# A change to a kernel

A Trainium2 kernel in raw Bass. Each change is traced through the code before it is run; then its result is given, and at the end why.

## The inputs

From the reference program:

~~~python
kernel_name = 'mk_perceiver_d2_seqx_r4_71cb23'
~~~

The reference program's inputs, by name, type and shape:

~~~text
x: float32 [2, 256, 256]
ctx_512: float32 [2, 4096, 128]
L0_xattn_Wq: float32 [256, 256]
L0_xattn_Wkv: float32 [512, 128]
L0_xattn_Wo: float32 [256, 256]
L0_attn_conv_w: float32 [256, 1, 4]
L0_attn_conv_b: float32 [256]
L0_attn_A: float32 [256, 16]
L0_attn_Bp_w: float32 [16, 256]
L0_attn_Bp_b: float32 [16]
L0_attn_Cp_w: float32 [16, 256]
L0_attn_Cp_b: float32 [16]
L0_attn_D: float32 [256]
L0_attn_gate_w: float32 [256, 256]
L0_attn_gate_b: float32 [256]
L0_attn_out_w: float32 [256, 256]
L0_attn_out_b: float32 [256]
L0_attn_ln_g: float32 [256]
L0_attn_ln_b: float32 [256]
L0_ffn_w_freq_real: float32 [256, 256]
L0_ffn_w_freq_imag: float32 [256, 256]
L0_ffn_bias: float32 [256]
L1_xattn_Wq: float32 [256, 256]
L1_xattn_bq: float32 [256]
L1_xattn_Wk: float32 [128, 256]
L1_xattn_bk: float32 [256]
L1_xattn_Wv: float32 [128, 256]
L1_xattn_bv: float32 [256]
L1_attn_wq: float32 [256, 256]
L1_attn_bq: float32 [256]
L1_attn_wk: float32 [256, 256]
L1_attn_bk: float32 [256]
L1_attn_wv: float32 [256, 256]
L1_attn_bv: float32 [256]
L1_attn_wo: float32 [256, 256]
L1_attn_bo: float32 [256]
L1_ffn_W1: float32 [8, 1024, 256]
L1_ffn_W2: float32 [8, 256, 1024]
L1_ffn_Wr: float32 [8, 256]
~~~

## The kernel

This version passes the check below. Parts that the changes do not touch are left out, as marked.

~~~python
from contextlib import ExitStack
import numpy as np
import concourse.bass as bass
from concourse import mybir
F32 = mybir.dt.float32
F32R = mybir.dt.float32r
U32 = mybir.dt.uint32
ALU = mybir.AluOpType
ACT = mybir.ActivationFunctionType
AX = mybir.AxisListType
P = 128
B, L, D = 2, 256, 256
T = B * L
NT = T // P
QT = L // P
KF = D // P
S, LAT = 4096, 128
H, DH = 16, 16
SCALE = DH ** -0.5
EPS = 1e-5
NST, TAPS = 16, 4
E, F = 8, 1024
FT = F // P
TOPU = 5
HU = H * TOPU
GH = 4
NG = B * H // GH
KT = S // P
CK = 1024
NC = S // CK
PK = 512
NPC = B * S // PK
RB = 3 * DH
RS = 2 * RB
VW = GH * (DH + 1)
UNITS = 32
MAX_STEPS = 27
TURN_STEP = 29
PRING = 4
ARENA = 11936
TURNS = {0: 1, 1: 2, 3: 3, 4: 4, 5: 5, 6: 6}
KST, VST = 16 * 2, 16
LOADQ, LOADK = 16 * 6, 16 * 3
VECS = ("L0_attn_conv_b", "L0_attn_D", "L0_attn_gate_b", "L1_xattn_bq", "L1_xattn_bk", "L1_attn_bq", "L1_attn_bk")
PACK = (("L0_attn_gate_w", D), ("L0_attn_out_w", D), ("L0_attn_Bp_w", NST), ("L0_attn_Cp_w", NST), ("L0_attn_Bp_w", NST),
        ("L0_attn_Cp_w", NST), ("L1_xattn_Wq", D), ("L1_xattn_Wk", LAT), ("L1_attn_wq", D), ("L1_attn_wk", D),
        ("L1_attn_wv", D), ("L1_attn_wo", D), ("L1_ffn_Wr", E), ("L0_attn_conv_w", TAPS), ("L0_attn_A", NST))
AS_IS = ("L1_xattn_Wq", "L0_attn_conv_w", "L0_attn_A")
ROWS = ("L0_attn_out_b", "L0_attn_ln_g", "L0_attn_ln_b", "L0_ffn_bias", "L1_xattn_bv", "L1_attn_bv", "L1_attn_bo",
        "L1_attn_bq")
def perceiver(nc, a):
    ctx = ExitStack()
    with ctx:
        def sb(name, shape, dt=F32):
            return ctx.enter_context(nc.sbuf_tensor(name, shape, dt))
        def sem(name):
            return ctx.enter_context(nc.semaphore(name))
        ps = ctx.enter_context(nc.psum_tensor("ps", [P, 8, 512], F32))
        def f32(v):
            return v.bitcast(F32)
        k_stack = sb("k_stack", [P, 2, 2, S], F32R)
        qm_stack = sb("qm_stack", [P, 2, 2, 2 * L], F32R)
        qe_stack = sb("qe_stack", [P, 2, 2, 2 * L], F32R)
        k_hi = sb("k_hi", [P, 2, 2, PK], F32R)
        k_lo = sb("k_lo", [P, 2, 2, PK], F32R)
        xn_hi = sb("xn_hi", [P, KF, T], F32R)[:, :, :]
        xn_lo = sb("xn_lo", [P, KF, T], F32R)[:, :, :]
        nm_t = sb("nm", [P, 8], F32R)
        ident_r = sb("ident_r", [P, P], F32R)
        bc_hl = sb("bc_hl", [64, T], F32R)
        sel_n = sb("sel_n", [64, 2 * NST], F32R)
        nm4 = sb("nm4", [1, L], F32R)
        ones_r = sb("ones_r", [1, P], F32R)
        q_hi = k_stack[:, 1, 0, 0:2 * T].rearrange("p (c t) -> p c t", c=2)
        q_lo = k_stack[:, 1, 0, 2 * T:4 * T].rearrange("p (c t) -> p c t", c=2)
        ident = sb("ident", [P, P])
        X = sb("X", [P, NT, D])
        xn = sb("xn", [P, NT, D])
        xnT = sb("xnT", [P, KF, T])
        stats = sb("stats", [P, NT, 6])
        mv = sb("mv", [P, NT, 2])
        minus_half = sb("minus_half", [P, NT])
        rstd = sb("rstd", [P, NT])
        w_a = sb("w_a", [P, KF, D])
        w_kv = sb("w_kv", [P, 2 * D])
        w_o = sb("w_o", [P, NG // B, D])
        w_all = sb("w_all", [P, KF, sum(n for _, n in PACK)])
        col = [0]
        def packed(*names):
            n = sum(w for _, w in names)
            v = w_all[:, :, col[0]:col[0] + n]
            col[0] += n
            return v
        w_gate, w_out, bc_w, w_q1, w_k1 = (packed(*PACK[i:j]) for i, j in ((0, 1), (1, 2), (2, 6), (6, 7), (7, 8)))
        w5 = [packed(PACK[i]) for i in range(8, 12)]
        w_r, conv_w, a_log = (packed(PACK[i]) for i in range(12, 15))
        bc_b = sb("bc_b", [64, 1])
        vecs = sb("vecs", [P, len(VECS), KF])
        a_dec = sb("a_dec", [P, KF, NST])
# ... lines 100 to 107 left out
        def carve(*shape):
            n = int(np.prod(shape))
            v = arena[:, off[0]:off[0] + n]
            off[0] += n
            assert off[0] <= ARENA, off[0]
            names = "abcd"[:len(shape)]
            if len(shape) == 1:
                return v
            return v.rearrange("p (%s) -> p %s" % (" ".join(names), " ".join(names)),
                               **{c: s for c, s in zip(names[1:], shape[1:])})
        v_grp = carve(2, KT, VW)
        probs = carve(PRING, 512)
        o_raw = carve(NG + 1, L)
        cx = carve(2, PK)
        v_stage = carve(2, NG // B, PK // P, VW)
        mxp = carve(8, NC)
        k_full = o_raw[:, 0:NG, :].rearrange("p g l -> p (g l)").rearrange("p (r k f) -> p r k f", r=2, k=2)
        off[0] = 0
        dft = carve(5, KF, D)
        wf = carve(2, KF, D)
        uf = carve(2, KF, D)
        assert off[0] <= 2 * KT * VW + PRING * 512 + (NG + 1) * L
        off[0] = 2 * KT * VW + PRING * 512 + (NG + 1) * L
        o_sum = carve(2, L)
        o_n = carve(NG, L)
        head_ones_t = sb("head_ones", [P, P])
        head_ones = head_ones_t[:, :]
# ... lines 135 to 186 left out
        w1, w2 = (carve(KF, F), w1_1), (w2_0, w2_1)
        parts6 = k_stack[:, :, :, :].rearrange("p a b k -> p (a b k)")
        def part6(i, par, n):
            lo = (4 * par + i) * KF * F
            return parts6[:, lo:lo + KF * F].rearrange("p (a b) -> p a b", a=n)
        w1_hi, w1_lo = ([part6(i, par, KF) for par in range(2)] for i in (0, 1))
        w2_hi, w2_lo = ([part6(i, par, FT) for par in range(2)] for i in (2, 3))
        stage1 = [v[:, :, :, :].rearrange("p a b k -> p (a b) k") for v in (qm_stack, qe_stack, k_hi, k_lo)]
        h_hi = [stage1[ft // 4][:, ft % 4, :] for ft in range(FT)]
        h_lo = [stage1[2 + ft // 4][:, ft % 4, :] for ft in range(FT)]
# ... lines 197 to 214 left out
        def flat6(v):
            return v.rearrange("p a b -> p (a b)")
        umask3 = sb("umask3", [HU, H, TOPU])
        umask = sb("umask", [HU, 8])
# ... lines 219 to 221 left out
        qd = nc.dram_tensor("q_parts", [2, NG, GH * DH, L], F32, kind="Internal").ap()
        kd = nc.dram_tensor("k_parts", [2, NG, GH * DH, S], F32, kind="Internal").ap()
        vd = nc.dram_tensor("v_parts", [NG, P, KT, VW], F32, kind="Internal").ap()
        sems = {}
        def s(name):
            if name not in sems:
                sems[name] = ctx.enter_context(nc.semaphore(name))
            return sems[name]
        block = ctx.enter_context(nc.Block())
        def scaled_rows(v, n):
            return v.unsqueeze(1).to_broadcast([P, n, D])
        @block.sync
        def _(sp):
# ... lines 235 to 242 left out
            def store_parts(b, nb, n, par):
                sp.wait_ge(s("kl_done"), 2 * n + 2)
                for i, part in enumerate((k_hi, k_lo)):
                    sp.dma_start(kd[i, 4 * b:4 * b + 4, :, bass.ds(nb * PK, PK)].rearrange(
                        "(c g) r k -> (g r) c k", g=2), f32(part[:, par, :, :])).then_inc(s(f"k_out{par}"), 16)
                sp.wait_ge(s("v_done"), 2 * n + 2 + 2)
                sp.dma_start(vd[4 * b:4 * b + 4, :, bass.ds(nb * 4, 4), :].rearrange("g p k v -> p g k v"),
                             v_stage[:, par, :, :, :]).then_inc(s(f"v_out{par}"), 16)
            def load_q(buf, name, g, par):
                for ab in range(2):
                    for blk, hl in enumerate((0, 0, 1)):
                        r = blk * 2 * DH + ab * DH
                        src = qd[hl, bass.ds(g, 1)].rearrange("g (r a d) q -> d (g r) a q", a=2, d=DH)[:, :, ab, :]
                        sp.dma_start(f32(buf[r:r + DH, par, :, ab * L:(ab + 1) * L]), src).then_inc(s(f"{name}{par}"), 16)
            def load_k(g, par, c):
                for blk, hl in enumerate((0, 1, 0)):
                    src = kd[hl, bass.ds(g, 1), :, c * CK:(c + 1) * CK].rearrange("g (r d) k -> d (g r) k", d=2 * DH)
                    sp.dma_start(f32(k_stack[blk * 2 * DH:(blk + 1) * 2 * DH, par, :, c * CK:(c + 1) * CK]), src
                                 ).then_inc(s(f"ks_in{par}{c}"), 16)
            def load_v(g, par):
                sp.dma_start(v_grp[:, par, :, :], vd[bass.ds(g, 1)].rearrange("g p k v -> p (g k) v")
                             ).then_inc(s(f"vs_in{par}"), 16)
            def chunk_traffic(b, nb, par, last=False):
                n = b * NPC // B + nb
                if not last:
                    sp.wait_ge(s("kv_ready"), 4 * n + 4)
                    load_ctx(n + 2, par)
                store_parts(b, nb, n, par)
            for n in range(NPC):
# ... lines 272 to 280 left out
                elif n == 3:
                    sp.wait_ge(s("q_out"), 16 * 2 * B)
                    sp.wait_ge(s("q_zero"), 1)
                    load_q(qm_stack, "qm_in", 0, 0)
                if n in (3, 5, 7, 9):
# ... lines 286 to 289 left out
                elif n == 11:
                    for p2 in range(2):
                        sp.wait_ge(s(f"v_out{p2}"), VST * (NC + 1))
                    sp.wait_ge(s("dft_done"), 1)
                    sp.wait_ge(s("q_zero"), 2)
                    load_q(qe_stack, "qe_in", 0, 0)
                    load_v(0, 0)
                elif n == 12:
# ... lines 298 to 300 left out
            for c in range(2, NC):
                load_k(1, 1, c)
            load_q(qe_stack, "qe_in", 1, 1)
            load_v(1, 1)
            for par in range(2):
                sp.wait_ge(s(f"k_out{par}"), KST * (NPC // 2 + 1))
                sp.wait_ge(s(f"v_out{par}"), VST * (NPC // 2 + 1))
            with sp.Fori(0, NG // 2 - 1) as i:
                for par in range(2):
                    g = i * 2 + par
                    sp.wait_ge(s("mx_ready"), (g + 1) * UNITS)
                    load_q(qm_stack, "qm_in", g + 2, par)
                    for c in range(NC):
                        sp.wait_ge(s("s_ready"), 2 * KT * g + 2 * (KT // NC) * (c + 1))
                        load_k(g + 2, par, c)
                    load_q(qe_stack, "qe_in", g + 2, par)
                    sp.wait_ge(s("pv_done"), KT * (g + 1) + 2)
                    load_v(g + 2, par)
# ... lines 319 to 325 left out
            def load_w1(e, par):
                sp.dma_start(w1[par].unsqueeze(1), a["w1T"][bass.ds(e, 1)].rearrange("e (c p) f -> p e c f", p=P)
                             ).then_inc(s(f"w1_in{par}"), 16)
            def load_w2(e, par):
                sp.dma_start(w2[par].unsqueeze(1), a["w2T"][bass.ds(e, 1)].rearrange("e (c p) d -> p e c d", p=P)
                             ).then_inc(s(f"w2_in{par}"), 16)
# ... lines 332 to 350 left out
            def step(ins):
                steps[0] += 1
                ins.then_inc(s("pool_step"), 1)
                pool.wait_ge(s("pool_step"), steps[0])
            def rstd_of(k):
                pool.wait_ge(s("ln_var"), k + 1)
                pool.tensor_tensor(rstd[:, :], mv[:, :, 1], minus_half[:, :], ALU.pow).then_inc(s("ln_rstd"), 1)
            def onezero(view, conds, fill=0.0):
                step(pool.memset(view, 1.0))
                for op, base, pat, mul in conds:
                    step(pool.affine_select(out=view, in_=view, compare_op=op, fill=fill, base=base,
                                            pattern=pat, channel_multiplier=mul))
# ... lines 363 to 412 left out
            def w1_low(e, par):
                pool.wait_ge(s("w1_hi_ready"), e + 1)
                pool.tensor_tensor(flat6(w1_lo[par]), flat6(w1[par]), f32(flat6(w1_hi[par])), ALU.subtract
                                   ).then_inc(s("w1_split"), 1)
            def w2_low(e, par):
                pool.wait_ge(s("w2_hi_ready"), e + 1)
                pool.tensor_tensor(flat6(w2_lo[par]), flat6(w2[par]), f32(flat6(w2_hi[par])), ALU.subtract
                                   ).then_inc(s("w2_split"), 1)
# ... lines 421 to 436 left out
            w2_low(0, 0)
            w1_low(1, 1)
            w2_low(1, 1)
            with pool.Fori(1, E // 2) as i:
                for par in range(2):
                    w1_low(2 * i + par, par)
                    w2_low(2 * i + par, par)
        @block.scalar
        def _(act):
            act.sem_inc(s("v_done"), 2)
            act.sem_inc(s("k_copied"), 2)
            act.sem_inc(s("p_ready"), 2)
            act.sem_inc(s("o_evac"), 1)
            act.sem_inc(s("hs_ready"), 4)
            act.wait_ge(s("x_in"), 16)
            act.dma_start(wf[:, :, :, :], a["freqT"].rearrange("m (c p) n -> p m c n", p=P)).then_inc(s("dft_in"), 16)
            act.dma_start(dft[:, :, :, :], a["dft"].rearrange("m (c p) n -> p m c n", p=P)).then_inc(s("dft_in"), 16)
            def xnT_0(k):
                act.wait_ge(s("ln_tr"), TURNS[k])
                act.activation(xnT[:, 0, :], ps[:, 6, :], ACT.Copy).then_inc(s("lnT_a"), 1)
            def project_out(n, par, turn, more=True):
                act.wait_ge(s(f"k_out{par}"), KST * (turn + 1))
                for k in range(2):
                    act.wait_ge(s("kv_ready"), 4 * n + k + 1)
                    act.activation(k_hi[:, par, k, :], ps[:, 4 + k, :], ACT.Copy)
                    act.activation(k_full[:, par, k, :], ps[:, 4 + k, :], ACT.Copy).then_inc(s("k_copied"), 1)
                act.wait_ge(s(f"v_out{par}"), VST * (turn + 1))
                for k in range(2):
                    act.wait_ge(s("kv_ready"), 4 * n + k + 3)
                    for kk in range(2):
                        dst = v_stage[:, par, :, 2 * k + kk, :].rearrange("p g (j v) -> p g j v", v=DH + 1)
                        src = ps[:, 6 + k, kk * D:(kk + 1) * D].rearrange("p (g j v) -> p g j v", g=4, j=GH)
                        ins = act.activation(dst[:, :, :, 0:DH], src, ACT.Copy)
                    ins.then_inc(s("v_done"), 1)
                    if k == 1 and more:
                        act.dma_start(cx[:, par, :], a["ctxT"][:, bass.ds((n + 2) * PK, PK)]
                                      ).then_inc(s(f"cx_in{par}"), 16)
            act.wait_ge(s("v_ones"), 1)
            for n in range(2):
                project_out(n, n, 0)
            act.wait_ge(s("ln_tr"), 1)
            act.activation(xnT[:, 0, :], ps[:, 2, :], ACT.Copy).then_inc(s("lnT_a"), 1)
            for c in range(KF):
                act.wait_ge(s("q_ready"), c + 1)
                act.activation(q_hi[:, c, :], ps[:, c, :], ACT.Copy).then_inc(s("q_hi_ready"), 1)
            project_out(2, 0, 1)
            act.wait_ge(s("uf_ready"), 1)
            act.activation(uf[:, :, :, :].rearrange("p a b c -> p (a b c)"),
                           ps[:, 0:2, :].rearrange("p a b -> p (a b)"), ACT.Copy).then_inc(s("uf_done"), 1)
            project_out(3, 1, 1)
            with act.Fori(1, NPC // 4 - 1) as i:
                for u4 in range(4):
                    project_out(4 * i + u4, u4 % 2, 2 * i + u4 // 2)
            for n in range(NPC - 4, NPC):
                project_out(n, n % 2, n // 2, more=n + 2 < NPC)
            act.dma_start(w_all[:, :, :], a["packed"].rearrange("(c p) n -> p c n", p=P)).then_inc(s("w_in"), 16)
            act.dma_start(w_v1[:, :], a["wv1"]).then_inc(s("w_in"), 16)
            act.dma_start(bc_b[:, :], a["bc_b"]).then_inc(s("w_in"), 16)
            act.dma_start(vecs[:, :, :], a["vecs"]).then_inc(s("w_in"), 16)
            act.dma_start(rows[:, :, :], a["rows"].unsqueeze(0).to_broadcast([P, len(ROWS), D])
                          ).then_inc(s("w_in"), 16)
            def exp_pass(g, par):
                for st in range(KT):
                    for bk in range(2):
                        act.wait_ge(s("s_ready"), 2 * KT * g + 2 * st + bk + 1)
                        act.wait_ge(s("pv_done"), KT * g + st + 1)
                        act.activation(probs[:, (2 * st + bk) % PRING, :], ps[:, 4 + bk, :], ACT.Exp,
                                       scale=SCALE).then_inc(s("p_ready"), 1)
                    if st == 2:
                        act.wait_ge(s("pv_done"), KT * g + 2)
                        act.activation(o_raw[:, bass.ds(g, 1), :], ps[:, 7 - par, 0:L].unsqueeze(1),
                                       ACT.Copy).then_inc(s("o_evac"), 1)
            act.wait_ge(s("kl_done"), 2 * NPC)
            act.wait_ge(s("pv_zero"), 1)
            with act.Fori(0, NG // 2 - 1) as i:
                for par in range(2):
                    exp_pass(2 * i + par, par)
            for par in range(2):
                exp_pass(NG - 2 + par, par)
            act.wait_ge(s("pv_done"), KT * NG + 2)
            act.activation(o_raw[:, NG, :], ps[:, 7, 0:L], ACT.Copy).then_inc(s("o_evac"), 1)
            act.wait_ge(s("w_in"), 16 * 5)
            act.activation(a_dec[:, :, :], a_log[:, :, :], ACT.Exp).then_inc(s("act_step"), 1)
            act.wait_ge(s("act_step"), 1)
            act.activation(a_dec[:, :, :], a_dec[:, :, :], ACT.Exp, scale=-1.0).then_inc(s("a_dec_ready"), 1)
            xnT_0(1)
            for c in range(KF):
                act.wait_ge(s("conv_ready"), c + 1)
                act.activation(u[:, c, :], conv[:, c, :], ACT.Silu).then_inc(s("u_ready"), 1)
            for c in range(KF):
                act.wait_ge(s("gate_mm"), c + 1)
                act.activation(gate[:, c, :], ps[:, c, :], ACT.Silu, bias=vecs[:, GB, c:c + 1]
                               ).then_inc(s("gate_ready"), 1)
            for n in range(NST):
                act.wait_ge(s("c_ready"), n + 1)
                if n >= 2:
                    act.wait_ge(s("hc_ready"), 2 * (n - 1))
                act.activation(c_bc[:, n % 2, :], ps[:, 2 + n % 2, :], ACT.Copy).then_inc(s("c_bc_ready"), 1)
            xnT_0(3)
            def w1_high(e, par, i):
                act.wait_ge(s(f"w1_in{par}"), 16 * (i + 1))
                act.activation(flat6(w1_hi[par]), flat6(w1[par]), ACT.Copy).then_inc(s("w1_hi_ready"), 1)
            def w2_high(e, par, i):
                act.wait_ge(s(f"w2_in{par}"), 16 * (i + 1))
                act.activation(flat6(w2_hi[par]), flat6(w2[par]), ACT.Copy).then_inc(s("w2_hi_ready"), 1)
            xnT_0(4)
            for c in range(KF):
                act.wait_ge(s("q1_mm"), c + 1)
                act.activation(q1T[:, c, :], ps[:, c, :], ACT.Identity, bias=vecs[:, BQ1, c:c + 1]
                               ).then_inc(s("q1_ready"), 1)
            for b in range(B):
                for un in range(8):
                    k = b * 8 + un
                    act.wait_ge(s("s4_ready"), k + 1)
                    if k >= 2:
                        act.wait_ge(s("av4_done"), k - 1)
                        act.wait_ge(s("p4_summed"), k - 1)
                    act.activation(p4[:, k % 2, :], ps[:, 4 + 2 * (k % 2):6 + 2 * (k % 2), :].rearrange(
                        "p a b -> p (a b)"), ACT.Exp).then_inc(s("p4_ready"), 1)
            xnT_0(5)
            for c in range(KF):
                act.wait_ge(s("qk5_mm"), c + 1)
                ins = act.activation(qT5[:, c, :], ps[:, c, :], ACT.Identity, bias=vecs[:, BQ5, c:c + 1])
            ins.then_inc(s("q5_ready"), 1)
            for c in range(KF):
                act.wait_ge(s("qk5_mm"), c + 3)
                ins = act.activation(kT5[:, c, :], ps[:, 2 + c, :], ACT.Identity, bias=vecs[:, BK5, c:c + 1])
            ins.then_inc(s("k5_ready"), 1)
            w1_high(0, 0, 0)
            for b in range(B):
                act.wait_ge(s("ss5_ready"), b + 1)
                act.wait_ge(s("nm5_ready"), b + 1)
                act.activation(p5[0:HU, b, :], ps[0:HU, 2 + b, 0:L], ACT.Exp, scale=SCALE, bias=c5[0:HU, b, 0:1],
                               accum_out=sum5[0:HU, b:b + 1]).then_inc(s("p5_ready"), 1)
            xnT_0(6)
            w2_high(0, 0, 0)
            act.wait_ge(s("r_ready"), 1)
            act.activation(p6.rearrange("p a b -> p (a b)"), r6.rearrange("p a b -> p (a b)"), ACT.Exp
                           ).then_inc(s("r_exp"), 1)
            def expert(e, between):
                for ft in range(FT):
                    act.wait_ge(s("hm_ready"), FT * e + ft + 1)
                    act.wait_ge(s("h_split"), FT * e + ft + 1)
                    act.activation(h_f[:, ft % 4, :], ps[:, ft % 4, :], ACT.Silu).then_inc(s("hs_ready"), 1)
                    if ft in between:
                        between[ft]()
            def w2_next(e, par, i):
                act.wait_ge(s("y_ready"), e)
                w2_high(e + 1, 1 - par, i)
# ... lines 586 to 593 left out
        def _(pe):
            def mm(out, lhsT, rhs, start=True, stop=True):
                return pe.matmul(out, lhsT, rhs, start=start, stop=stop, skip_group_check=True)
            pe.sem_inc(s("pv_done"), 2)
            def transpose_xn(k, bank=6):
                pe.wait_ge(s("ln_xn"), TURNS[k])
                for c in range(KF):
                    for j in range(NT):
                        ins = pe.transpose(ps[:, bank + c, j * P:(j + 1) * P], xn[:, j, c * P:(c + 1) * P], ident[:, :])
                ins.then_inc(s("ln_tr"), 1)
                pe.wait_ge(s("lnT_a"), TURNS[k])
                pe.wait_ge(s("lnT_d"), TURNS[k])
            def project(par, i, m):
                n = 2 * i + par
                if m == 0:
                    pe.wait_ge(s(f"cx_in{par}"), 16 * (i + 1))
                if m < 2:
                    pe.wait_ge(s("k_copied"), 2 * n + m + 1)
                    ins = mm(ps[:, 4 + m, :], w_kv[:, m * P:(m + 1) * P], cx[:, par, :])
                else:
                    pe.wait_ge(s("v_done"), 2 * n + m - 1)
                    for kk in range(2):
                        t = 2 * (m - 2) + kk
                        ins = mm(ps[:, 4 + m, kk * D:(kk + 1) * D], cx[:, par, t * P:(t + 1) * P], w_kv[:, D:2 * D])
                ins.then_inc(s("kv_ready"), 1)
            pe.wait_ge(s("wkv_in"), 16)
            for n in range(2):
                for m in range(4):
                    project(n, 0, m)
            pe.wait_ge(s("pool_step"), 3)
            transpose_xn(0, 2)
            pe.wait_ge(s("w0_in"), 16)
            for m in range(KF):
                for c in range(KF):
                    ins = mm(ps[:, m, :], w_a[:, c, m * P:(m + 1) * P], xnT[:, c, :], c == 0, c == KF - 1)
                ins.then_inc(s("q_ready"), 1)
            for m in range(4):
                project(0, 1, m)
            pe.wait_ge(s("dft_in"), 32)
            pe.wait_ge(s("q_hi_ready"), KF)
            pe.wait_ge(s("q_lo_ready"), KF)
            terms = (((0, 0), (1, 2)), ((0, 1), (1, 0)))
            for r in range(2):
                for m in range(KF):
                    n = 0
                    for wi, ti in terms[r]:
                        for c in range(KF):
                            ins = mm(ps[:, r, m * D:(m + 1) * D], wf[:, wi, c, m * P:(m + 1) * P], dft[:, ti, c, :],
                                     n == 0, n == 3)
                            n += 1
            ins.then_inc(s("uf_ready"), 1)
            for m in range(4):
                project(1, 1, m)
            pe.wait_ge(s("uf_done"), 1)
            for m in range(KF):
                n = 0
                for r in range(2):
                    for c in range(KF):
                        ins = mm(ps[:, 2, m * D:(m + 1) * D], dft[:, 3 + r, c, m * P:(m + 1) * P], uf[:, r, c, :],
                                 n == 0, n == 3)
                        n += 1
            ins.then_inc(s("m_mm"), 1)
            def max_half(g, par, k):
                un, hf = k // 2, k % 2
                c, j, qt = un // 8, (un % 8) // 2, un % 2
                if k == 0:
                    pe.wait_ge(s(f"qm_in{par}"), LOADQ * grp(g, par))
                if k % 16 == 0:
                    pe.wait_ge(s(f"ks_in{par}{c}"), LOADK * grp(g, par))
                if k == 0 and not (isinstance(g, int) and g == 0):
                    pe.wait_ge(s("nm_row"), g)
                if hf == 0:
                    pe.wait_ge(s("mx_used"), UNITS * g + un + 1)
                q0 = (j % 2) * L + qt * P
                k0 = c * CK + hf * 512
                ins = mm(ps[:, 2 * (un % 2) + hf, :], qm_stack[0:RS, par, j // 2, q0:q0 + P],
                         k_stack[0:RS, par, j // 2, k0:k0 + 512])
                if hf == 1:
                    ins.then_inc(s("mx_ready"), 1)
            def grp(g, par):
                if isinstance(g, int):
                    return g // 2 + 1
                return loads[0]
            loads = [None]
            def max_turn(g):
                pe.wait_ge(s("nm_ready"), g + 1)
                for c in range(8):
                    ins = mm(ps[0:1, c // 4, (c % 4) * P:(c % 4 + 1) * P], nm_t[:, c:c + 1], ident_r[:, :])
                ins.then_inc(s("nmt_ready"), 1)
            def scores(g, par, st, bk):
                if st == 0 and bk == 0:
                    pe.wait_ge(s(f"qe_in{par}"), LOADQ * grp(g, par))
                    pe.wait_ge(s("nm_row"), (g + 1))
                pe.wait_ge(s("p_ready"), 2 * KT * g + 2 * st + bk + 1)
                for ab in range(2):
                    ins = mm(ps[:, 4 + bk, ab * L:(ab + 1) * L],
                             k_stack[0:RS + 1, par, bk, st * P:(st + 1) * P],
                             qe_stack[0:RS + 1, par, bk, ab * L:(ab + 1) * L])
                ins.then_inc(s("s_ready"), 1)
            def values(g, par, st):
                if st == 0:
                    pe.wait_ge(s(f"vs_in{par}"), 16 * grp(g, par))
                    pe.wait_ge(s("o_evac"), g + 1)
                pe.wait_ge(s("p_ready"), 2 * KT * g + 2 * st + 4)
                for j in range(GH):
                    ins = mm(ps[32 * j:32 * j + DH + 1, 6 + par, 0:L],
                             v_grp[:, par, st, j * (DH + 1):(j + 1) * (DH + 1)],
                             probs[:, (2 * st + j // 2) % PRING, (j % 2) * L:(j % 2 + 1) * L], st == 0, st == KT - 1)
                ins.then_inc(s("pv_done"), 1)
            def halves_at(st, slot):
                return [k for k in range(2 * UNITS) if 3 * k * MAX_STEPS // (2 * UNITS) == 3 * st + slot]
            def group_pass(g, par, following, load_now, load_next):
                def max_part(st, slot):
                    if following:
                        loads[0] = load_next
                        for k in halves_at(st, slot):
                            max_half(g + 1, 1 - par, k)
                def scores_part(st, bk):
                    if st + 1 < KT:
                        loads[0] = load_now
                        scores(g, par, st + 1, bk)
                    elif following:
                        loads[0] = load_next
                        scores(g + 1, 1 - par, 0, bk)
                for st in range(KT):
                    scores_part(st, 0)
                    max_part(st, 0)
                    scores_part(st, 1)
                    max_part(st, 1)
                    if following and st == TURN_STEP:
                        max_turn(g + 1)
                    loads[0] = load_now
                    values(g, par, st)
                    max_part(st, 2)
            un = 0
            for n in range(4, NPC):
                for m in range(4):
                    project(n % 2, n // 2, m)
                    if n >= 5 and m >= 1 and un < UNITS:
                        if un == 0:
                            pe.wait_ge(s("m_ready"), 1)
                        max_half(0, 0, 2 * un)
                        max_half(0, 0, 2 * un + 1)
                        un += 1
            max_turn(0)
            pe.wait_ge(s("k_copied"), 2 * NPC + 2)
            pe.wait_ge(s("v_done"), 2 * NPC + 2)
            pe.wait_ge(s("pv_zero"), 1)
            pe.wait_ge(s("ones_rows"), 2)
            for bk in range(2):
                scores(0, 0, 0, bk)
            with pe.Fori(0, NG // 2 - 1) as i:
                group_pass(2 * i, 0, True, i + 1, i + 1)
                group_pass(2 * i + 1, 1, True, i + 1, i + 2)
            group_pass(NG - 2, 0, True, NG // 2, NG // 2)
            group_pass(NG - 1, 1, False, NG // 2, NG // 2)
            pe.wait_ge(s("o_evac"), NG + 2)
            pe.wait_ge(s("masks_ready"), 1)
            for g in range(NG):
                if g >= 2:
                    pe.wait_ge(s("o_norm"), g - 1)
                mm(ps[:, g % 2, 0:L], head_ones, o_raw[:, g + 1, :]).then_inc(s("o_sums"), 1)
            pe.wait_ge(s("wo_in"), 16 * GH)
            for j in range(NT):
                b = j // QT
                pe.wait_ge(s("o_norm"), 4 * (b + 1))
                for g in range(4):
                    ins = mm(ps[:, 2 + j // 2, (j % 2) * D:(j % 2 + 1) * D], o_n[:, 4 * b + g, (j % 2) * P:(j % 2 + 1) * P],
                             w_o[:, g, :], g == 0, g == 3)
            ins.then_inc(s("y1_ready"), 1)
            transpose_xn(1)
            pe.wait_ge(s("w_in"), 16 * 5)
            for m in range(KF):
                for c in range(KF):
                    ins = mm(ps[:, m, :], w_gate[:, c, m * P:(m + 1) * P], xnT[:, c, :], c == 0, c == KF - 1)
                ins.then_inc(s("gate_mm"), 1)
            pe.wait_ge(s("u_ready"), KF)
            for c in range(KF):
                ins = mm(ps[0:64, 2, :], bc_w[:, c, :], u[:, c, :], c == 0, c == KF - 1)
            ins.then_inc(s("bc_mm"), 1)
            pe.wait_ge(s("gate_ready"), KF)
            pe.wait_ge(s("bc_ready"), 1)
            def add_states(n):
                for c in range(KF):
                    k = KF * n + c
                    pe.wait_ge(s("hc_ready"), k + 1)
                    mm(ps[:, 4 + c, :], ident[:, :], hc[:, k % 4, :], n == 0, n == NST - 1).then_inc(s("hc_used"), 1)
            for n in range(NST):
                if n >= 2:
                    pe.wait_ge(s("b_used"), n - 1)
                mm(ps[:, n % 2, :], sel_n[:, n:n + 1].to_broadcast([64, P]), bc_hl[:, :]).then_inc(s("b_ready"), 1)
                if n >= 2:
# ... lines 786 to 818 left out
            for b in range(B):
                pe.wait_ge(s("c4_in"), 32 * (b + 1))
                for un in range(8):
                    k = b * 8 + un
                    qt, c = un // 4, un % 4
                    if k >= 2:
                        pe.wait_ge(s("mx4_used"), k - 1)
                    if b and un < 2:
                        pe.wait_ge(s("p4_ready"), 8 * b)
                    for hf in range(2):
# ... lines 829 to 836 left out
                def scores4(un):
                    k = b * 8 + un
                    if un >= 2:
                        pe.wait_ge(s("p4_ready"), k - 1)
                    for t in range(4):
                        kt = 4 * un + t
                        o = ps[:, 4 + 2 * (k % 2) + t // 2, (t % 2) * L:(t % 2 + 1) * L]
                        mm(o, ctxT[:, kt * P:(kt + 1) * P], qpT[:, b * L:(b + 1) * L], True, False)
                        ins = mm(o, ones_r[:, :], nm4[:, :], False, True)
                    ins.then_inc(s("s4_ready"), 1)
                def values4(un):
                    k = b * 8 + un
                    pe.wait_ge(s("p4_ready"), k + 1)
                    for t in range(4):
                        kt = 4 * un + t
                        ins = mm(ps[:, 0, 0:L], ctxN[:, kt, :], p4[:, k % 2, t * L:(t + 1) * L], kt == 0, kt == KT - 1)
                    ins.then_inc(s("av4_done"), 1)
# ... lines 854 to 945 left out
            with pe.Fori(0, E // 2) as i:
                for par in range(2):
# ... lines 948 to 959 left out
                    for ft in range(FT):
                        pe.wait_ge(s("h_split"), FT * e + ft + 1 + 4)
                        for j in range(NT):
                            n = 0
                            for v, w in ((h_hi, w2_hi), (h_hi, w2_lo), (h_lo, w2_hi)):
                                ins = mm(ps[:, 4 + j, 0:D], v[ft][:, j * P:(j + 1) * P], w[par][:, ft, :],
                                         ft == 0 and n == 0, ft == FT - 1 and n == 2)
                                n += 1
                    ins.then_inc(s("y_ready"), 1)
        @block.vector
        def _(dve):
            steps = [0]
            def step(ins):
                steps[0] += 1
                ins.then_inc(s("dve_step"), 1)
                dve.wait_ge(s("dve_step"), steps[0])
            dve.sem_inc(s("mx_used"), 2)
            dve.sem_inc(s("y_used"), NT)
            dve.sem_inc(s("h_split"), 4)
            def tiles(bank):
                return ps[:, bank:bank + 2, :].rearrange("p a (b d) -> p (a b) d", d=D)
            def layernorm(k, src, transposed=True):
                for j in range(NT):
                    ins = dve.bn_stats(stats[:, j, :], src[:, j, :])
                step(ins)
                for j in range(NT):
                    ins = dve.bn_aggr(mv[:, j, :], stats[:, j, :])
                step(ins)
                dve.tensor_scalar(mv[:, :, 1], mv[:, :, 1], EPS, None, ALU.add).then_inc(s("ln_var"), 1)
                dve.wait_ge(s("ln_rstd"), k + 1)
                for j in range(NT):
                    ins = dve.tensor_scalar(xn[:, j, :], src[:, j, :], mv[:, j, 0:1], rstd[:, j:j + 1],
                                            ALU.subtract, ALU.mult)
                if not transposed:
                    step(ins)
                    return
                ins.then_inc(s("ln_xn"), 1)
            def xnT_1(k):
                dve.wait_ge(s("ln_tr"), TURNS[k])
                dve.tensor_copy(xnT[:, 1, :], ps[:, 7, :]).then_inc(s("lnT_d"), 1)
            dve.memset(v_stage, 1.0).then_inc(s("v_ones"), 1)
            dve.wait_ge(s("x_in"), 16)
            layernorm(0, X)
            dve.memset(f32(qm_stack[:, :, :, :]), 0.0).then_inc(s("q_zero"), 1)
            dve.wait_ge(s("ln_tr"), 1)
            dve.tensor_copy(xnT[:, 1, :], ps[:, 3, :]).then_inc(s("lnT_d"), 1)
            for c in range(KF):
                dve.wait_ge(s("q_hi_ready"), c + 1)
                dve.tensor_tensor(q_lo[:, c, :], ps[:, c, :], f32(q_hi[:, c, :]), ALU.subtract
                                  ).then_inc(s("q_lo_ready"), 1)
            dve.memset(f32(qe_stack[:, :, :, :]), 0.0).then_inc(s("q_zero"), 1)
            dve.memset(w_o[:, :, :], 0.0).then_inc(s("wo_zero"), 1)
            dve.memset(f32(k_stack[RS:RS + 1, 0, :, :]), 1.0).then_inc(s("ones_rows"), 1)
            dve.wait_ge(s("q_out"), 16 * 2 * B)
            dve.memset(f32(k_stack[RS:RS + 1, 1, :, :]), 1.0).then_inc(s("ones_rows"), 1)
            dve.wait_ge(s("m_mm"), 1)
            dve.tensor_copy(m_dft[:, :, :].rearrange("p a b -> p (a b)"), ps[:, 2, :]).then_inc(s("m_ready"), 1)
            dve.wait_ge(s("m_ready"), 1)
            dve.sem_inc(s("dft_done"), 1)
            def max_pass(g, par):
                for un in range(UNITS):
                    c, j, qt = un // 8, (un % 8) // 2, un % 2
                    dve.wait_ge(s("mx_ready"), UNITS * g + un + 1)
                    dve.tensor_reduce(mxp[:, 2 * j + qt, c:c + 1],
                                      ps[:, 2 * (un % 2):2 * (un % 2) + 2, :].rearrange("p a b -> p (a b)"),
                                      AX.X, ALU.max).then_inc(s("mx_used"), 1)
                dve.wait_ge(s("mx_used"), UNITS * (g + 1) + 2)
                dve.tensor_reduce(nm_t[:, :], mxp, AX.X, ALU.max, negate=True).then_inc(s("nm_ready"), 1)
                dve.wait_ge(s("nmt_ready"), g + 1)
                dve.tensor_copy(qe_stack[RS:RS + 1, par, :, :], ps[0:1, 0:2, :]).then_inc(s("nm_row"), 1)
            dve.wait_ge(s("q_zero"), 2)
            max_pass(0, 0)
            dve.wait_ge(s("v_done"), 2 * NPC + 2)
            dve.memset(ps[:, 6:8, 0:L], 0.0).then_inc(s("pv_zero"), 1)
            with dve.Fori(0, NG // 2 - 1) as i:
                for par in range(2):
                    max_pass(2 * i + par + 1, 1 - par)
            max_pass(NG - 1, 1)
            for g in range(NG):
                dve.wait_ge(s("o_sums"), g + 1)
                step(dve.reciprocal(o_sum[:, g % 2, :], ps[:, g % 2, 0:L]))
                dve.tensor_tensor(o_n[:, g, :], o_raw[:, g + 1, :], o_sum[:, g % 2, :], ALU.mult
                                  ).then_inc(s("o_norm"), 1)
            dve.wait_ge(s("y1_ready"), 1)
            step(dve.tensor_tensor(X[:, :, :], X[:, :, :], tiles(2), ALU.add))
            layernorm(1, X)
            for c in range(KF):
                step(dve.memset(xpad[:, c, :, 0:TAPS - 1], 0.0))
            dve.wait_ge(s("ln_tr"), 2)
            xnT_1(1)
            dve.wait_ge(s("lnT_d"), 2)
            dve.wait_ge(s("lnT_a"), 2)
            dve.wait_ge(s("w_in"), 16 * 5)
            for c in range(KF):
                step(dve.tensor_copy(xpad[:, c, :, TAPS - 1:], xnT[:, c, :].rearrange("p (b l) -> p b l", b=B)))
                cv = conv[:, c, :].rearrange("p (b l) -> p b l", b=B)
                step(dve.tensor_scalar(cv, xpad[:, c, :, 0:L], conv_w[:, c, 0:1], vecs[:, CB, c:c + 1],
                                       ALU.mult, ALU.add))
                for t in range(1, TAPS):
                    ins = dve.scalar_tensor_tensor(cv, xpad[:, c, :, t:t + L], conv_w[:, c, t:t + 1], cv,
                                                   ALU.mult, ALU.add)
                    if t < TAPS - 1:
                        step(ins)
                ins.then_inc(s("conv_ready"), 1)
            dve.wait_ge(s("bc_mm"), 1)
            step(dve.tensor_scalar(bcf[0:64, :], ps[0:64, 2, :], bc_b[:, 0:1], None, ALU.add))
            step(dve.tensor_copy(bc_hl[:, :], bcf[0:64, :]))
            dve.tensor_tensor(bc_hl[32:64, :], bcf[32:64, :], f32(bc_hl[32:64, :]), ALU.subtract
                              ).then_inc(s("bc_ready"), 1)
            dve.wait_ge(s("u_ready"), KF)
            dve.wait_ge(s("a_dec_ready"), 1)
            k = 0
            for n in range(NST):
                dve.wait_ge(s("b_ready"), n + 1)
                if n >= 2:
                    dve.wait_ge(s("h_ready"), KF * (n - 1))
                for c in range(KF):
                    ins = dve.tensor_tensor(b_in[:, 2 * (n % 2) + c, :], u[:, c, :], ps[:, n % 2, :], ALU.mult)
                    if c == KF - 1:
                        ins.then_inc(s("b_used"), 1)
                dve.wait_ge(s("b_used"), n + 1)
                for c in range(KF):
                    if k >= 4:
                        dve.wait_ge(s("hc_ready"), k - 3)
                    for b in range(B):
                        ins = dve.tensor_tensor_scan(h_st[:, k % 4, b * L:(b + 1) * L],
                                                     a_dec[:, c, n:n + 1].to_broadcast([P, L]),
                                                     b_in[:, 2 * (n % 2) + c, b * L:(b + 1) * L], 0.0, ALU.mult, ALU.add)
                    ins.then_inc(s("h_ready"), 1)
                    k += 1
            dve.wait_ge(s("h_ready"), k)
# ... lines 1091 to 1104 left out
            def add_rows(i):
                step(dve.tensor_tensor(X[:, :, :], X[:, :, :], scaled_rows(rows[:, i, :], NT), ALU.add))
# ... lines 1107 to 1255 left out
_LAYOUT = {
# ... lines 1257 to 1266 left out
def dft_tables():
    k = np.arange(D)
    w = 2 * np.pi * ((k[:, None] * k[None, :]) % D) / D
    c, sn = np.cos(w), np.sin(w)
    return np.stack([c, sn, -sn, c / D, sn / D]).astype(np.float32)
def kernel(**inputs):
    import concourse.bacc as _bacc
# ... lines 1274 to 1288 left out
    for name, v in arrays.items():
        a[name[3:]] = nc.dram_tensor(name, v.shape, mybir.dt.from_np(v.dtype), kind="ExternalInput").ap()
    a["out"] = nc.dram_tensor("out", (T, D), F32, kind="ExternalOutput").ap()
    perceiver(nc, a)
    r = _run(nc, [arrays], core_ids=[0])
    return r.results[0]["out"].reshape(B, L, D)
~~~

## The check

Each version is built for the chip and then run in the instruction-level simulator with its race detector on. The run must end, and the outputs must be finite and agree with the reference within bounds. A version can fail by a data race, a semaphore race, a deadlock, NaN or inf, wrong values, a read of memory that it has not written, or a refusal by the build. The simulator fills memory that was never written with NaN and refuses most reads of bytes that still belong to an earlier tile.

## Change 1, to the kernel above

~~~diff
--- before.py
+++ after.py
@@ -34,8 +34,8 @@
 RS = 2 * RB
 VW = GH * (DH + 1)
 UNITS = 32
-MAX_STEPS = 27
-TURN_STEP = 29
+MAX_SLOTS = 84
+TURN_SLOT = 29, 1
 PRING = 4
 ARENA = 11936
 TURNS = {0: 1, 1: 2, 3: 3, 4: 4, 5: 5, 6: 6}
@@ -495,24 +495,31 @@
             act.dma_start(vecs[:, :, :], a["vecs"]).then_inc(s("w_in"), 16)
             act.dma_start(rows[:, :, :], a["rows"].unsqueeze(0).to_broadcast([P, len(ROWS), D])
                           ).then_inc(s("w_in"), 16)
-            def exp_pass(g, par):
+            def max_row(g, par):
+                act.wait_ge(s("nmt_ready"), g + 1)
+                act.activation(qe_stack[RS:RS + 1, par, 1, :], ps[0:1, 1, :], ACT.Copy).then_inc(s("nm_row_b"), 1)
+            def exp_pass(g, par, following=True):
                 for st in range(KT):
                     for bk in range(2):
                         act.wait_ge(s("s_ready"), 2 * KT * g + 2 * st + bk + 1)
                         act.wait_ge(s("pv_done"), KT * g + st + 1)
                         act.activation(probs[:, (2 * st + bk) % PRING, :], ps[:, 4 + bk, :], ACT.Exp,
                                        scale=SCALE).then_inc(s("p_ready"), 1)
+                    if st == TURN_SLOT[0] and following:
+                        max_row(g + 1, 1 - par)
                     if st == 2:
                         act.wait_ge(s("pv_done"), KT * g + 2)
                         act.activation(o_raw[:, bass.ds(g, 1), :], ps[:, 7 - par, 0:L].unsqueeze(1),
                                        ACT.Copy).then_inc(s("o_evac"), 1)
+            act.wait_ge(s("q_zero"), 2)
+            max_row(0, 0)
             act.wait_ge(s("kl_done"), 2 * NPC)
             act.wait_ge(s("pv_zero"), 1)
             with act.Fori(0, NG // 2 - 1) as i:
                 for par in range(2):
                     exp_pass(2 * i + par, par)
             for par in range(2):
-                exp_pass(NG - 2 + par, par)
+                exp_pass(NG - 2 + par, par, par == 0)
             act.wait_ge(s("pv_done"), KT * NG + 2)
             act.activation(o_raw[:, NG, :], ps[:, 7, 0:L], ACT.Copy).then_inc(s("o_evac"), 1)
             act.wait_ge(s("w_in"), 16 * 5)
@@ -662,6 +669,7 @@
                     pe.wait_ge(s(f"ks_in{par}{c}"), LOADK * grp(g, par))
                 if k == 0 and not (isinstance(g, int) and g == 0):
                     pe.wait_ge(s("nm_row"), g)
+                    pe.wait_ge(s("nm_row_b"), g)
                 if hf == 0:
                     pe.wait_ge(s("mx_used"), UNITS * g + un + 1)
                 q0 = (j % 2) * L + qt * P
@@ -685,11 +693,8 @@
                     pe.wait_ge(s(f"qe_in{par}"), LOADQ * grp(g, par))
                     pe.wait_ge(s("nm_row"), (g + 1))
                 pe.wait_ge(s("p_ready"), 2 * KT * g + 2 * st + bk + 1)
-                for ab in range(2):
-                    ins = mm(ps[:, 4 + bk, ab * L:(ab + 1) * L],
-                             k_stack[0:RS + 1, par, bk, st * P:(st + 1) * P],
-                             qe_stack[0:RS + 1, par, bk, ab * L:(ab + 1) * L])
-                ins.then_inc(s("s_ready"), 1)
+                mm(ps[:, 4 + bk, :], k_stack[0:RS + 1, par, bk, st * P:(st + 1) * P], qe_stack[0:RS + 1, par, bk, :]
+                   ).then_inc(s("s_ready"), 1)
             def values(g, par, st):
                 if st == 0:
                     pe.wait_ge(s(f"vs_in{par}"), 16 * grp(g, par))
@@ -701,13 +706,15 @@
                              probs[:, (2 * st + j // 2) % PRING, (j % 2) * L:(j % 2 + 1) * L], st == 0, st == KT - 1)
                 ins.then_inc(s("pv_done"), 1)
             def halves_at(st, slot):
-                return [k for k in range(2 * UNITS) if 3 * k * MAX_STEPS // (2 * UNITS) == 3 * st + slot]
+                return [k for k in range(2 * UNITS) if k * MAX_SLOTS // (2 * UNITS) == 3 * st + slot]
             def group_pass(g, par, following, load_now, load_next):
                 def max_part(st, slot):
                     if following:
                         loads[0] = load_next
                         for k in halves_at(st, slot):
                             max_half(g + 1, 1 - par, k)
+                        if (st, slot) == TURN_SLOT:
+                            max_turn(g + 1)
                 def scores_part(st, bk):
                     if st + 1 < KT:
                         loads[0] = load_now
@@ -720,8 +727,6 @@
                     max_part(st, 0)
                     scores_part(st, 1)
                     max_part(st, 1)
-                    if following and st == TURN_STEP:
-                        max_turn(g + 1)
                     loads[0] = load_now
                     values(g, par, st)
                     max_part(st, 2)
@@ -1026,7 +1031,7 @@
                 dve.wait_ge(s("mx_used"), UNITS * (g + 1) + 2)
                 dve.tensor_reduce(nm_t[:, :], mxp, AX.X, ALU.max, negate=True).then_inc(s("nm_ready"), 1)
                 dve.wait_ge(s("nmt_ready"), g + 1)
-                dve.tensor_copy(qe_stack[RS:RS + 1, par, :, :], ps[0:1, 0:2, :]).then_inc(s("nm_row"), 1)
+                dve.tensor_copy(qe_stack[RS:RS + 1, par, 0, :], ps[0:1, 0, :]).then_inc(s("nm_row"), 1)
             dve.wait_ge(s("q_zero"), 2)
             max_pass(0, 0)
             dve.wait_ge(s("v_done"), 2 * NPC + 2)
~~~

### Trace

1. The diff, hunk by hunk.
 - Constants: `MAX_STEPS`/`TURN_STEP` become `MAX_SLOTS = 84` and `TURN_SLOT = 29, 1`.
 - Scalar: new `max_row(g, par)` copies PSUM bank 1, partition 0 to `qe_stack[RS, par, 1, :]` and increments `nm_row_b`. It is called in `exp_pass` at step 29, and once as `max_row(0, 0)` before the passes. The last pass gets `following=False`.
 - PE `max_half`: an added wait on `nm_row_b`.
 - PE `scores`: two 256-column matmuls become one of 512 columns, banks 4 and 5.
 - PE `halves_at`, `max_part`, `group_pass`: new spacing, and the turn moves into `max_part`.
 - Vector: the copy now covers only `qe_stack[RS, par, 0, :]` from bank 0.

2. Spacing. The slot is `k * 84 // 128`. For k = 0 it is 0, for k = 64 it is 42 (step 14, slot 0), and for k = 127 it is 10668 // 128 = 83, which is step 27, slot 2. All 128 halves are issued by step 27, before the turn at (29, 1). `max_turn(g + 1)` waits on `nm_ready >= g + 2`, which needs the 32 units of group g+1, all issued. `MAX_STEPS` and `TURN_STEP` have no remaining use in the printed lines.

3. Can the turn and the new ACT wait block each other? At step 29 ACT has run its exps for step 29, then `max_row(g + 1, 1 - par)` waits for `nmt_ready >= g + 2`. PE reaches the turn after `scores(g, par, 30, 1)`, whose wait is `p_ready >= 64g + 60 + 1 + 1 = 64g + 62`. With two initial increments this is 60 exps of the group, the last being step 29, bank half 1, which ACT issues before `max_row`. The turn then needs only DVE's `nm_ready`. PE is not waiting for an exp of step 30, so no cycle exists. After the turn, `values(29)` needs `p_ready >= 64g + 62`, which is met already.

4. Counts of `max_row`. One call is made for group 0. Every pass with a following group makes one: 6 in the loop (NG = 8, three trips of two) and one for pass 6. The total is 8, one per group, matching the eight `nm_row` increments.

5. Operand legality. The 512-column matmul fills exactly one 2 KiB bank, within the limit the Trainium skill gives for one matmul. `qe_stack[0:RS + 1, par, bk, :]` is 97 partitions by 2L = 512. The ACT copy reads PSUM at partition 0 and writes SBUF at partition 96, one partition and 512 elements; the ACT engine may access both memories. DVE used the same start partitions for its row.

6. Are banks 0 and 1 protected until both readers finish? DVE reads bank 0 and ACT reads bank 1, so the two engines use different banks. The next writer is `max_half(g, par, 0)`, which waits on `nm_row >= g` and now `nm_row_b >= g`. For g = 1 this needs both copies of group 0; for g = 7, both copies of group 6. After group 7's row, the next writes to banks 0 and 1 are the `head_ones` matmuls behind `o_evac >= NG + 2`. The last `o_evac` increment comes from an ACT instruction after `max_row(7, 1)`, and the Trainium skill's PSUM page states ScalarE's queue is strict FIFO. DVE's bank 0 read for that group precedes `nm_row >= 8`, which PE already waited for. This closes.

7. Does the ACT write overlap an older reader of the same row? `max_row(g + 1, 1 - par)` overwrites the row last read by the scores of group g−1. `nmt_ready` is incremented by a later matmul on PE, and the skill's TensorE page says matmuls complete in program order. The zero fill of `qe_stack` is ahead by `q_zero >= 2` on ACT. The `load_q` copies fill rows up to 95 (`r = blk * 32 + ab * 16`), not row 96. No conflict there.

8. Who orders the new ACT write before its reader? `scores(g, par, 0, 1)` reads `qe_stack[0:97, par, 1, :]`, and row 96 now comes from ACT. Beside the one on `qe_in{par}`, its waits are `nm_row >= g + 1` (taken at bk = 0) and `p_ready >= 64g + 2`. The former now covers only half 0. No line in `scores` waits on `nm_row_b`.

9. Does `p_ready` order it for g >= 1? For g = 1, the bk = 1 wait is 66, which with the two initial increments is 64 exps, all of group 0. ACT issues `max_row(1, 1)` after step 29 and before the exps of steps 30 and 31, and ACT is FIFO, so the row is written by then. The same holds for g = 4 (258, or 256 exps) and g = 7 (450, or 448 exps). The later groups are covered.

10. Does it hold for g = 0? The wait is `p_ready >= 2`, and `act.sem_inc(s("p_ready"), 2)` at the start of ACT meets that with no exp at all. The other waits before the first scores are these:
 - `k_copied >= 2 * NPC + 2` and `v_done >= 2 * NPC + 2`: the last increments come from `project_out(15, ...)`, which precedes `max_row(0, 0)` on ACT.
 - `pv_zero >= 1`: DVE, after its own half and `v_done`.
 - `ones_rows >= 2`: DVE. `qe_in0`: a DMA by SP.
 - `nm_row >= 1`: DVE's copy of half 0.

None follows ACT's row copy.

11. Could the wait in `max_half` close it? `nm_row_b >= 1` is first met at `max_half(1, 1, 0)`, in `max_part(0, 0)` of `group_pass(0, ...)`. That comes after both initial `scores(0, 0, 0, bk)` and `scores(0, 0, 1, 0)` in PE order, so the read at bk = 1 is already issued. Between `project_out` and `max_row(0, 0)` ACT also issues five DMA starts, and both readers of the turn start from `nmt_ready >= 1`. The ACT write to row 96, half 1, and the PE read of it are unordered. The omitted lines do not fall inside `scores` or between `max_turn(0)` and the first scores.

12. Weighing. Spacing, turn, bank reuse and operand shapes all close. The fault is group 0's read of the ACT half row with no wait that follows its write. If the read came first it would take the zeros of the memset, finite bytes already written, so neither a hang nor an uninitialised read precedes it. A wrong shift would depend on timing, while the missing order exists on every schedule. The forecast is a data race on `qe_stack` between ACT and PE.

Verdict before the run: it fails with a data race (chance of passing: 4 in 100).

### Result

The version failed with a data race.

~~~text
RaceCondition: Single-core race (core 0)
READ(qe_stack) without proper synchronization with prior op WRITE(qe_stack) which is Activation instruction #154, but this READ is only synchronized with Activation instructions through #148.
Prior Instruction I-1057 : ACT Activation wait:S[nmt_ready]>=1 out=[dt.float32r@qe_stack_set+197120:[[2048, 1], [1, 512]]] in=[dt.float32@ps_set+512:[[4096, 1], [1, 512]], 0, 1, 0] func=ActivationFunctionType.Copy  update:S[nm_row_b]++1
Current Instruction I-2989 :  PE Matmult wait:S[p_ready]>=2 out=[dt.float32@ps_set+2560:[[4096, 128], [1, 512]]] in=[dt.float32r@qe_stack_set+512:[[2048, 97], [1, 512]], dt.float32r@k_stack_set+4096:[[16384, 97], [1, 128]]] start_tensor_calc=True stop_tensor_calc=True tile_size=(128, 128) tile_position=(0, 0)  update:S[s_ready]++1
~~~

## Trying a fix

Steps 8 and 10 found it. The write I-1057 is `max_row(0, 0)`, offset 197120 = 96 * 2048 + 512; the read I-2989 is `scores(0, 0, 0, 1)`, whose `p_ready` >= 2 the initial increment meets. PE needs a wait on `nm_row_b` beside the one on `nm_row`.

~~~diff
--- before.py
+++ after.py
@@ -693,4 +693,5 @@
                     pe.wait_ge(s(f"qe_in{par}"), LOADQ * grp(g, par))
                     pe.wait_ge(s("nm_row"), (g + 1))
+                    pe.wait_ge(s("nm_row_b"), (g + 1))
                 pe.wait_ge(s("p_ready"), 2 * KT * g + 2 * st + bk + 1)
                 mm(ps[:, 4 + bk, :], k_stack[0:RS + 1, par, bk, st * P:(st + 1) * P], qe_stack[0:RS + 1, par, bk, :]
~~~

The wait counts the increment attached to ACT's copy, so both halves of row 96 are written before `scores` of any group reads them. The new risk is a deadlock. For g = 0, `max_turn(0)` precedes the wait on PE; for later groups the turn at slot (29, 1) precedes the scores issued at step 31, and ACT needs only step 29's exps, whose scores and values are already issued. The remaining doubt is a second race that the first one hid. Chance of passing: 92 in 100.

The patched version passed the check.

The run confirms that the added wait removes the race and that no deadlock or second fault shows in the simulator; it does not isolate the spacing or the turn, and the patched version was not run on a chip. The patch cures the fault with a little more order than needed: the bk = 0 scores of group 0, which read half 0, now also wait for ACT's copy of half 1. The split copy stays.

## Why change 1 failed

The deciding rule comes from the code and the Trainium skill: engines run in parallel and are ordered only by semaphores. Before the change one DVE copy wrote both halves before `nm_row`, so the wait in `scores` on that semaphore protected either read. A chip could read the memset's zeros or a partly written row and shift those scores wrongly; not run.

The trace in hindsight. Steps 8 and 10 decided it. Step 9's counts hold: 66, 258 and 450 less the initial 2 give 64, 256 and 448 exps, which in ACT's order follow the row copy for those groups. Step 11 rightly rules out `max_half`, whose first `nm_row_b` wait comes after the read.

Step 2 is false in its numbers. With `UNITS = 32`, `2 * UNITS` is 64, so there are 64 halves, not 128, and the slot is `k * 84 // 64`. The last half, k = 63, falls in slot 5292 // 64 = 82, which is step 27, slot 1, so its conclusion that all halves come before the turn still holds.

The patched version's pass agrees in the simulator with the closings on spacing, deadlock and bank reuse.

To carry over. When one engine's copy is split between two engines with a new semaphore, check that every reader of the moved half is ordered after the new copy, by that semaphore or by another wait that can be met only after the copy, as `p_ready` is for the later groups here. Test the first trip separately, because initial increments can satisfy a wait that orders the later trips.
